# A change to a kernel

A Trainium2 kernel in Tile for eight cores. Each change is traced through the code before it is run; then its result is given, and at the end why.

## The kernel

This version passes the check below.

~~~python
import numpy as np
import concourse.bass as bass
import concourse.tile as tile
from concourse import mybir
F32 = mybir.dt.float32
BF16 = mybir.dt.bfloat16
AF = mybir.ActivationFunctionType
OP = mybir.AluOpType
AX = mybir.AxisListType
SHARD = ("core_a", "core_b", "hbm")
GROUPS = [list(range(8))]
H, DH, D, S, E, FF = 16, 16, 256, 256, 8, 384
CAP = 1024.0
def input_shard_spec():
    return {
        "x": (SHARD, None, None),
        "ctx_1024": (SHARD, None, None),
        "mask_Bx1x1xS2_fk0": (SHARD, None, None, None),
    }
def kernel(tc, ins, outs):
    nc = tc.nc
    out = outs[0]
    x_d = ins["x"][0].rearrange("(t p) d -> p t d", p=128)
    c_d = ins["ctx_1024"][0].rearrange("(t p) d -> p t d", p=128)
    m_d = ins["mask_Bx1x1xS2_fk0"][0, 0]
    par = (np.arange(128) // 16) % 2
    eo_d = nc.inline_tensor(np.stack([1 - par, par], 1).astype(np.float32), name="eo")
    with (
        tc.sbuf_pool(name="w", bufs=1) as wp,
        tc.sbuf_pool(name="s", bufs=1) as sp,
        tc.sbuf_pool(name="r", bufs=3) as rp,
        tc.psum_pool(name="big", bufs=2) as pb,
        tc.psum_pool(name="sm", bufs=4) as ps,
    ):
        x_sb = sp.tile([128, 2, D], BF16, name="x_sb")
        nc.sync.dma_start(out=x_sb[:], in_=x_d)
        c_sb = sp.tile([128, 2, D], BF16, name="c_sb")
        nc.scalar.dma_start(out=c_sb[:], in_=c_d)
        W = {}
        def loadw(n, eng):
            t = wp.tile([128, 2, D], BF16, name=n)
            eng.dma_start(out=t[:], in_=ins["L0_xattn_" + n].rearrange("(k p) n -> p k n", p=128))
            W[n] = t
        def loadb(n, eng):
            t = wp.tile([128, 2], BF16, name=n)
            eng.dma_start(out=t[:], in_=ins["L0_xattn_" + n].rearrange("(k p) -> p k", p=128))
            W[n] = t
        eo = wp.tile([128, 2], F32, name="eo_sb")
        ident = wp.tile([128, 128], BF16, name="ident")
        nc.gpsimd.memset(ident[:], 0.0)
        nc.gpsimd.affine_select(out=ident[:], in_=ident[:], compare_op=OP.not_equal, fill=1.0, base=0,
                                pattern=[[-1, 128]], channel_multiplier=1)
        warm = sp.tile([128, 1], F32, name="warm")
        nc.vector.memset(warm[:], 0.0)
        nc.scalar.activation(warm[:], warm[:], AF.Exp)
        loadw("Wk", nc.sync)
        loadw("Wq", nc.sync)
        mkb = wp.tile([128, 2], BF16, name="mkb")
        nc.gpsimd.dma_start(out=eo[:], in_=eo_d[:, :])
        loadb("bk", nc.gpsimd)
        loadb("bq", nc.gpsimd)
        nc.gpsimd.dma_start(out=mkb[:], in_=m_d.rearrange("o (k p) -> p (o k)", p=128))
        loadw("Wv", nc.sync)
        loadw("Wo", nc.sync)
        loadb("bv", nc.gpsimd)
        bo = wp.tile([128, D], BF16, name="bo")
        nc.sync.dma_start(out=bo[:], in_=ins["L0_xattn_bo"].rearrange("(o n) -> o n", o=1).broadcast_to([128, D]))
        wg = wp.tile([128, 2, E], BF16, name="wg")
        nc.sync.dma_start(out=wg[:], in_=ins["L0_ffn_w_gate"].rearrange("(k p) n -> p k n", p=128))
        fc, pj = [], []
        for e in range(E):
            t = wp.tile([128, 2, 2 * FF], BF16, name=f"fc{e}")
            nc.sync.dma_start(out=t[:], in_=ins["L0_ffn_c_fc"][e].rearrange("(k p) n -> p k n", p=128))
            fc.append(t)
            t = wp.tile([128, 3, D], BF16, name=f"pj{e}")
            nc.sync.dma_start(out=t[:], in_=ins["L0_ffn_c_proj"][e].rearrange("(k p) n -> p k n", p=128))
            pj.append(t)
        mhalf = wp.tile([128, 1], F32, name="mhalf")
        nc.gpsimd.memset(mhalf[:], -0.5)
        ebase = wp.tile([128, E], F32, name="ebase")
        nc.gpsimd.memset(ebase[:], float(np.e))
        ones = wp.tile([128, 128], BF16, name="ones")
        nc.gpsimd.memset(ones[:], 1.0)
        va = sp.tile([128, 2, H, DH + 1], BF16, name="va")
        nc.gpsimd.memset(va[:], 1.0)
        def layernorm(src, dst, tag):
            st = rp.tile([128, nc.vector.BN_STATS_DIM], F32, name="st", tag="st")
            mv = rp.tile([128, 2], F32, name="mv", tag="mv")
            rs = rp.tile([128, 1], F32, name="rs", tag="rs")
            nc.vector.bn_stats(st[:], src)
            nc.vector.bn_aggr(mv[:], st[:])
            nc.gpsimd.tensor_scalar(rs[:], mv[:, 1:2], 1e-5, None, OP.add)
            nc.gpsimd.tensor_tensor(rs[:], rs[:], mhalf[:], OP.pow)
            nc.vector.tensor_scalar(dst, src, mv[:, 0:1], rs[:], OP.subtract, OP.mult)
        xn = sp.tile([128, 2, D], BF16, name="xn")
        layernorm(x_sb[:, 0, :], xn[:, 0, :], "a")
        cT_ps = ps.tile([128, 2, S], BF16, name="cT_ps", tag="sm")
        for t in range(2):
            for k in range(2):
                nc.tensor.transpose(cT_ps[:, k, t * 128 : (t + 1) * 128], c_sb[:, t, k * 128 : (k + 1) * 128], ident[:])
        cT = sp.tile([128, 2, S], BF16, name="cT")
        nc.scalar.copy(cT[:], cT_ps[:])
        def transp(src, dst, eng, bias=None):
            tp = ps.tile([128, 2, 128], BF16, name="tp", tag="sm")
            for k in range(2):
                nc.tensor.transpose(tp[:, k, :], src[:, k * 128 : (k + 1) * 128], ident[:])
            eng(dst, tp[:])
        xnT = [sp.tile([128, 2, 128], BF16, name=f"xnT{t}") for t in range(2)]
        transp(xn[:, 0, :], xnT[0][:], nc.vector.tensor_copy)
        k_ps = ps.tile([128, 2, S], F32, name="k_ps", tag="sm")
        for m in range(2):
            for k in range(2):
                nc.tensor.matmul(k_ps[:, m, :], W["Wk"][:, k, m * 128 : (m + 1) * 128], cT[:, k, :], start=(k == 0), stop=(k == 1))
        bkz = sp.tile([128, 2, 2], F32, name="bkz")
        bqf = sp.tile([128, 2], F32, name="bqf")
        mk = sp.tile([128, 2], F32, name="mk")
        for p_ in range(2):
            nc.gpsimd.tensor_scalar(bkz[:, p_, :], W["bk"][:], eo[:, p_ : p_ + 1], None, OP.mult)
        nc.gpsimd.tensor_copy(bqf[:], W["bq"][:])
        nc.gpsimd.tensor_scalar(mk[:], mkb[:], -1e9, None, OP.mult)
        kz = [sp.tile([128, 2, S], BF16, name=f"kz{i}") for i in range(2)]
        for m in range(2):
            nc.vector.tensor_scalar(kz[0][:, m, :], k_ps[:, m, :], eo[:, 0:1], bkz[:, 0, m : m + 1], OP.mult, OP.add)
            nc.scalar.activation(kz[1][:, m, :], k_ps[:, m, :], AF.Identity, scale=eo[:, 1:2], bias=bkz[:, 1, m : m + 1])
        qT = [sp.tile([128, 2, 128], BF16, name=f"qT{t}") for t in range(2)]
        def qproj(t, engs):
            q_ps = ps.tile([128, 2, 128], F32, name="q_ps", tag="sm")
            for m in range(2):
                for k in range(2):
                    nc.tensor.matmul(q_ps[:, m, :], W["Wq"][:, k, m * 128 : (m + 1) * 128], xnT[t][:, k, :], start=(k == 0), stop=(k == 1))
            for m in range(2):
                if engs[m] is nc.scalar:
                    nc.scalar.activation(qT[t][:, m, :], q_ps[:, m, :], AF.Identity, bias=bqf[:, m : m + 1])
                else:
                    nc.vector.tensor_scalar(qT[t][:, m, :], q_ps[:, m, :], bqf[:, m : m + 1], None, OP.add)
        qproj(0, (nc.vector, nc.scalar))
        lgt, pt = {}, {}
        def logits(t, g, k):
            lg = pb.tile([128, 2, 4, 128], F32, name="lg", tag="big")
            for j in range(4):
                for rr in range(2):
                    r = 2 * g + rr
                    m, pr = j // 2, j % 2
                    sl = slice(32 * r, 32 * r + 32)
                    nc.tensor.matmul(lg[:, rr, j, :], kz[pr][sl, m, k * 128 : (k + 1) * 128], qT[t][sl, m, :], tile_position=(32 * r, 0))
            p = rp.tile([128, 2, 4, 128], BF16, name="p", tag="p", bufs=5)
            nc.scalar.activation(p[:], lg[:], AF.Exp, bias=mk[:, k : k + 1], scale=0.25)
            pt[(t, g, k)] = p
        logits(0, 0, 0)
        logits(0, 0, 1)
        v_ps = ps.tile([128, 2, D], F32, name="v_ps", tag="sm")
        for t in range(2):
            for k in range(2):
                nc.tensor.matmul(v_ps[:, t, :], cT[:, k, t * 128 : (t + 1) * 128], W["Wv"][:, k, :], start=(k == 0), stop=(k == 1))
            nc.vector.tensor_copy(va[:, t, :, 0:DH], v_ps[:, t, :].rearrange("p (h d) -> p h d", h=H))
        layernorm(x_sb[:, 1, :], xn[:, 1, :], "b")
        transp(xn[:, 1, :], xnT[1][:], nc.vector.tensor_copy)
        qproj(1, (nc.vector, nc.vector))
        bvf = sp.tile([128, 2], F32, name="bvf")
        nc.gpsimd.tensor_copy(bvf[:], W["bv"][:])
        xb = sp.tile([128, 2, D], F32, name="xb")
        for t in range(2):
            nc.gpsimd.tensor_tensor(xb[:, t, :], x_sb[:, t, :], bo[:], OP.add)
        o_t = {}
        def av(t, g):
            if g == 0:
                o_t[t] = ps.tile([128, H, DH + 1], F32, name="o_ps", tag="sm")
            for rr in range(2):
                for j in range(4):
                    h = 8 * (j // 2) + 2 * (2 * g + rr) + j % 2
                    for k in range(2):
                        nc.tensor.matmul(o_t[t][:, h, :], pt[(t, g, k)][:, rr, j, :], va[:, k, h, :], start=(k == 0), stop=(k == 1))
        x2 = [sp.tile([128, D], F32, name=f"x2_{t}") for t in range(2)]
        hT = [sp.tile([128, 2, 128], BF16, name=f"hT{t}") for t in range(2)]
        ok = [sp.tile([128, H], BF16, name=f"ok{t}") for t in range(2)]
        wt = [sp.tile([128, E], F32, name=f"wt{t}") for t in range(2)]
        sel = [sp.tile([128, E], BF16, name=f"sel{t}") for t in range(2)]
        def finish_attn(t):
            o_ps = o_t[t]
            rc = sp.tile([128, H, 1], F32, name=f"rc{t}")
            nc.vector.reciprocal(rc[:], o_ps[:, :, DH : DH + 1])
            at = sp.tile([128, H, DH], BF16, name=f"at{t}")
            nc.vector.tensor_tensor(at[:], o_ps[:, :, 0:DH], rc[:].broadcast_to([128, H, DH]), OP.mult)
            tp = ps.tile([128, 2, 128], BF16, name="tp", tag="sm")
            atT = sp.tile([128, 2, 128], BF16, name=f"atT{t}")
            atf = at[:].rearrange("p h d -> p (h d)")
            for k in range(2):
                nc.tensor.transpose(tp[:, k, :], atf[:, k * 128 : (k + 1) * 128], ident[:])
            for k in range(2):
                nc.vector.tensor_scalar(atT[:, k, :], tp[:, k, :], bvf[:, k : k + 1], None, OP.add)
            w_ps = ps.tile([128, D], F32, name="w_ps", tag="sm")
            for k in range(2):
                nc.tensor.matmul(w_ps[:], atT[:, k, :], W["Wo"][:, k, :], start=(k == 0), stop=(k == 1))
            nc.vector.tensor_tensor(x2[t][:], w_ps[:], xb[:, t, :], OP.add)
            x2n = sp.tile([128, D], BF16, name=f"x2n{t}")
            layernorm(x2[t][:], x2n[:], f"c{t}")
            transp(x2n[:], hT[t][:], nc.vector.tensor_copy)
            okt = sp.tile([128, H], F32, name=f"okt{t}")
            rcf = rc[:].rearrange("p h o -> p (h o)")
            nc.gpsimd.tensor_scalar(okt[:], rcf, 1e-30, None, OP.is_ge)
            nc.gpsimd.tensor_scalar(rcf, rcf, 1e30, None, OP.is_le)
            nc.gpsimd.tensor_tensor(ok[t][:], okt[:], rcf, OP.mult)
        def gate(t):
            g_ps = ps.tile([128, E], F32, name="g_ps", tag="sm")
            for k in range(2):
                nc.tensor.matmul(g_ps[:], hT[t][:, k, :], wg[:, k, :], start=(k == 0), stop=(k == 1))
            gl = sp.tile([128, E], F32, name=f"gl{t}")
            top = sp.tile([128, 8], F32, name=f"top{t}")
            ex = sp.tile([128, E], F32, name=f"ex{t}")
            sm = sp.tile([128, 1], F32, name=f"sm{t}")
            nc.vector.tensor_copy(gl[:], g_ps[:])
            nc.vector.max(top[:], gl[:])
            nc.gpsimd.tensor_scalar(ex[:], gl[:], top[:, 0:1], None, OP.subtract)
            nc.gpsimd.tensor_tensor(ex[:], ebase[:], ex[:], OP.pow)
            nc.gpsimd.tensor_scalar(sel[t][:], gl[:], top[:, 1:2], None, OP.is_ge)
            nc.vector.reduce_sum(sm[:], ex[:], axis=AX.X)
            nc.vector.reciprocal(sm[:], sm[:])
            nc.vector.scalar_tensor_tensor(wt[t][:], ex[:], sm[:], sel[t][:], OP.mult, OP.mult)
        hs, acc = {}, {}
        def up(t, e):
            hp = pb.tile([128, 2, 512], F32, name="hp", tag="big")
            for j in range(6):
                o_ = hp[:, j // 3, (j % 3) * 128 : (j % 3 + 1) * 128]
                for k in range(2):
                    nc.tensor.matmul(o_, fc[e][:, k, j * 128 : (j + 1) * 128], hT[t][:, k, :], start=(k == 0), stop=(k == 1))
            sl = rp.tile([128, 384], BF16, name="sl", tag="sl", bufs=3)
            nc.scalar.activation(sl[:], hp[:, 0, 0:384], AF.Silu)
            hh = rp.tile([128, 384], BF16, name="hh", tag="hh", bufs=5)
            nc.vector.tensor_tensor(hh[:], hp[:, 1, 0:384], sl[:], OP.mult)
            hs[(t, e)] = hh
        res = [sp.tile([128, D], BF16, name=f"res{t}") for t in range(2)]
        def down(t, e):
            hh = hs.pop((t, e))
            yp = ps.tile([128, D], F32, name="yp", tag="sm")
            for j in range(3):
                nc.tensor.matmul(yp[:], hh[:, j * 128 : (j + 1) * 128], pj[e][:, j, :], start=(j == 0), stop=(j == 2))
            src = acc.get(t, x2[t])
            dst = res[t] if e == E - 1 else rp.tile([128, D], F32, name="acc", tag="acc", bufs=3)
            nc.vector.scalar_tensor_tensor(dst[:], yp[:], wt[t][:, e : e + 1], src[:], OP.mult, OP.add)
            acc[t] = dst
        every = [sp.tile([128, 8, D], BF16, name=f"every{t}") for t in range(2)]
        def send(t):
            with tc.collective(replica_groups=GROUPS, shared_outs=[every[t][:]], sems=1) as cc:
                (recv,) = cc.sems
                inc = cc.remote_dma_broadcast_einops(every[t][:], res[t][:], remote_sem=recv, repeat="R p f -> S p R f")
                cc.wait_inc(recv, inc, acquire=[every[t][:]])
            nc.sync.dma_start(out=out.rearrange("r (t p) d -> p t r d", p=128)[:, t], in_=every[t][:])
        logits(0, 1, 0)
        logits(0, 1, 1)
        av(0, 0)
        logits(1, 0, 0)
        av(0, 1)
        logits(1, 0, 1)
        finish_attn(0)
        gate(0)
        logits(1, 1, 0)
        av(1, 0)
        logits(1, 1, 1)
        LAG = 3
        up(0, 0)
        av(1, 1)
        finish_attn(1)
        gate(1)
        units = [(t, e) for t in range(2) for e in range(E)]
        for i in range(1, 2 * E + LAG):
            if i < 2 * E:
                up(*units[i])
            if i >= LAG:
                down(*units[i - LAG])
                if units[i - LAG] == (0, E - 1):
                    send(0)
        send(1)
~~~

## The check

Each version is built for the chip and then run in the instruction-level simulator with its race detector on. The run must end, and the outputs must be finite and agree with the reference within bounds. A version can fail by a data race, a semaphore race, a deadlock, NaN or inf, wrong values, a read of memory that it has not written, or a refusal by the build. The simulator fills memory that was never written with NaN and refuses most reads of bytes that still belong to an earlier tile. Tile gives a tile its slot at its first write; tiles of one tag take their slots in the order in which the code first writes them, while other ready work may be reordered; a deadlock over slots is found when the kernel is built.

## Change 1, to the kernel above

~~~diff
--- before.py
+++ after.py
@@ -23,8 +23,6 @@
     x_d = ins["x"][0].rearrange("(t p) d -> p t d", p=128)
     c_d = ins["ctx_1024"][0].rearrange("(t p) d -> p t d", p=128)
     m_d = ins["mask_Bx1x1xS2_fk0"][0, 0]
-    par = (np.arange(128) // 16) % 2
-    eo_d = nc.inline_tensor(np.stack([1 - par, par], 1).astype(np.float32), name="eo")
     with (
         tc.sbuf_pool(name="w", bufs=1) as wp,
         tc.sbuf_pool(name="s", bufs=1) as sp,
@@ -50,19 +48,30 @@
         nc.gpsimd.memset(ident[:], 0.0)
         nc.gpsimd.affine_select(out=ident[:], in_=ident[:], compare_op=OP.not_equal, fill=1.0, base=0,
                                 pattern=[[-1, 128]], channel_multiplier=1)
+        mhalf = wp.tile([128, 1], F32, name="mhalf")
+        nc.gpsimd.memset(mhalf[:], -0.5)
+        nc.vector.memset(eo[:, 0:1], 0.0)
+        for r in range(4):
+            nc.vector.memset(eo[32 * r : 32 * r + 16, 0:1], 1.0)
+        nc.vector.tensor_scalar(eo[:, 1:2], eo[:, 0:1], -1.0, 1.0, OP.mult, OP.add)
+        ebase = wp.tile([128, E], F32, name="ebase")
+        nc.vector.memset(ebase[:], float(np.e))
+        ones = wp.tile([128, 128], BF16, name="ones")
+        nc.vector.memset(ones[:], 1.0)
+        va = sp.tile([128, 2, H, DH + 1], BF16, name="va")
+        nc.vector.memset(va[:], 1.0)
         warm = sp.tile([128, 1], F32, name="warm")
         nc.vector.memset(warm[:], 0.0)
         nc.scalar.activation(warm[:], warm[:], AF.Exp)
         loadw("Wk", nc.sync)
         loadw("Wq", nc.sync)
         mkb = wp.tile([128, 2], BF16, name="mkb")
-        nc.gpsimd.dma_start(out=eo[:], in_=eo_d[:, :])
-        loadb("bk", nc.gpsimd)
-        loadb("bq", nc.gpsimd)
-        nc.gpsimd.dma_start(out=mkb[:], in_=m_d.rearrange("o (k p) -> p (o k)", p=128))
+        loadb("bk", nc.sync)
+        loadb("bq", nc.sync)
+        nc.sync.dma_start(out=mkb[:], in_=m_d.rearrange("o (k p) -> p (o k)", p=128))
         loadw("Wv", nc.sync)
         loadw("Wo", nc.sync)
-        loadb("bv", nc.gpsimd)
+        loadb("bv", nc.sync)
         bo = wp.tile([128, D], BF16, name="bo")
         nc.sync.dma_start(out=bo[:], in_=ins["L0_xattn_bo"].rearrange("(o n) -> o n", o=1).broadcast_to([128, D]))
         wg = wp.tile([128, 2, E], BF16, name="wg")
@@ -75,22 +84,13 @@
             t = wp.tile([128, 3, D], BF16, name=f"pj{e}")
             nc.sync.dma_start(out=t[:], in_=ins["L0_ffn_c_proj"][e].rearrange("(k p) n -> p k n", p=128))
             pj.append(t)
-        mhalf = wp.tile([128, 1], F32, name="mhalf")
-        nc.gpsimd.memset(mhalf[:], -0.5)
-        ebase = wp.tile([128, E], F32, name="ebase")
-        nc.gpsimd.memset(ebase[:], float(np.e))
-        ones = wp.tile([128, 128], BF16, name="ones")
-        nc.gpsimd.memset(ones[:], 1.0)
-        va = sp.tile([128, 2, H, DH + 1], BF16, name="va")
-        nc.gpsimd.memset(va[:], 1.0)
         def layernorm(src, dst, tag):
             st = rp.tile([128, nc.vector.BN_STATS_DIM], F32, name="st", tag="st")
             mv = rp.tile([128, 2], F32, name="mv", tag="mv")
             rs = rp.tile([128, 1], F32, name="rs", tag="rs")
             nc.vector.bn_stats(st[:], src)
             nc.vector.bn_aggr(mv[:], st[:])
-            nc.gpsimd.tensor_scalar(rs[:], mv[:, 1:2], 1e-5, None, OP.add)
-            nc.gpsimd.tensor_tensor(rs[:], rs[:], mhalf[:], OP.pow)
+            nc.gpsimd.scalar_tensor_tensor(rs[:], mv[:, 1:2], 1e-5, mhalf[:], OP.add, OP.pow)
             nc.vector.tensor_scalar(dst, src, mv[:, 0:1], rs[:], OP.subtract, OP.mult)
         xn = sp.tile([128, 2, D], BF16, name="xn")
         layernorm(x_sb[:, 0, :], xn[:, 0, :], "a")
@@ -119,9 +119,12 @@
         nc.gpsimd.tensor_copy(bqf[:], W["bq"][:])
         nc.gpsimd.tensor_scalar(mk[:], mkb[:], -1e9, None, OP.mult)
         kz = [sp.tile([128, 2, S], BF16, name=f"kz{i}") for i in range(2)]
-        for m in range(2):
-            nc.vector.tensor_scalar(kz[0][:, m, :], k_ps[:, m, :], eo[:, 0:1], bkz[:, 0, m : m + 1], OP.mult, OP.add)
-            nc.scalar.activation(kz[1][:, m, :], k_ps[:, m, :], AF.Identity, scale=eo[:, 1:2], bias=bkz[:, 1, m : m + 1])
+        def kevac(c):
+            cs = slice(c * 128, (c + 1) * 128)
+            for m in range(2):
+                nc.vector.tensor_scalar(kz[0][:, m, cs], k_ps[:, m, cs], eo[:, 0:1], bkz[:, 0, m : m + 1], OP.mult, OP.add)
+                nc.scalar.activation(kz[1][:, m, cs], k_ps[:, m, cs], AF.Identity, scale=eo[:, 1:2], bias=bkz[:, 1, m : m + 1])
+        kevac(0)
         qT = [sp.tile([128, 2, 128], BF16, name=f"qT{t}") for t in range(2)]
         def qproj(t, engs):
             q_ps = ps.tile([128, 2, 128], F32, name="q_ps", tag="sm")
@@ -147,6 +150,7 @@
             nc.scalar.activation(p[:], lg[:], AF.Exp, bias=mk[:, k : k + 1], scale=0.25)
             pt[(t, g, k)] = p
         logits(0, 0, 0)
+        kevac(1)
         logits(0, 0, 1)
         v_ps = ps.tile([128, 2, D], F32, name="v_ps", tag="sm")
         for t in range(2):
@@ -225,48 +229,62 @@
                     nc.tensor.matmul(o_, fc[e][:, k, j * 128 : (j + 1) * 128], hT[t][:, k, :], start=(k == 0), stop=(k == 1))
             sl = rp.tile([128, 384], BF16, name="sl", tag="sl", bufs=3)
             nc.scalar.activation(sl[:], hp[:, 0, 0:384], AF.Silu)
-            hh = rp.tile([128, 384], BF16, name="hh", tag="hh", bufs=5)
+            hh = rp.tile([128, 384], BF16, name="hh", tag="hh", bufs=7)
             nc.vector.tensor_tensor(hh[:], hp[:, 1, 0:384], sl[:], OP.mult)
             hs[(t, e)] = hh
-        res = [sp.tile([128, D], BF16, name=f"res{t}") for t in range(2)]
-        def down(t, e):
-            hh = hs.pop((t, e))
-            yp = ps.tile([128, D], F32, name="yp", tag="sm")
+        res = {(t, d): sp.tile([128, n], BF16, name=f"res{t}{d}") for t, d, n in ((0, 0, D), (1, 0, 128), (1, 1, 128))}
+        every = {k: sp.tile([128, 8, v.shape[1]], BF16, name=f"every{k[0]}{k[1]}") for k, v in res.items()}
+        def down(t, e, d0=0, n=D):
+            hh = hs[(t, e)]
+            yp = ps.tile([128, n], F32, name="yp", tag="sm")
             for j in range(3):
-                nc.tensor.matmul(yp[:], hh[:, j * 128 : (j + 1) * 128], pj[e][:, j, :], start=(j == 0), stop=(j == 2))
-            src = acc.get(t, x2[t])
-            dst = res[t] if e == E - 1 else rp.tile([128, D], F32, name="acc", tag="acc", bufs=3)
-            nc.vector.scalar_tensor_tensor(dst[:], yp[:], wt[t][:, e : e + 1], src[:], OP.mult, OP.add)
-            acc[t] = dst
-        every = [sp.tile([128, 8, D], BF16, name=f"every{t}") for t in range(2)]
-        def send(t):
-            with tc.collective(replica_groups=GROUPS, shared_outs=[every[t][:]], sems=1) as cc:
+                nc.tensor.matmul(yp[:], hh[:, j * 128 : (j + 1) * 128], pj[e][:, j, d0 : d0 + n], start=(j == 0), stop=(j == 2))
+            key = (t, d0 // 128)
+            src = acc.get(key)
+            src = x2[t][:, d0 : d0 + n] if src is None else src[:]
+            dst = res[key] if e == E - 1 else rp.tile([128, n], F32, name="acc", tag=f"acc{key}", bufs=2)
+            nc.vector.scalar_tensor_tensor(dst[:], yp[:], wt[t][:, e : e + 1], src, OP.mult, OP.add)
+            acc[key] = dst
+        def send(t, d):
+            r, ev = res[(t, d)], every[(t, d)]
+            n = r.shape[1]
+            with tc.collective(replica_groups=GROUPS, shared_outs=[ev[:]], sems=1) as cc:
                 (recv,) = cc.sems
-                inc = cc.remote_dma_broadcast_einops(every[t][:], res[t][:], remote_sem=recv, repeat="R p f -> S p R f")
-                cc.wait_inc(recv, inc, acquire=[every[t][:]])
-            nc.sync.dma_start(out=out.rearrange("r (t p) d -> p t r d", p=128)[:, t], in_=every[t][:])
+                inc = cc.remote_dma_broadcast_einops(ev[:], r[:], remote_sem=recv, repeat="R p f -> S p R f")
+                cc.wait_inc(recv, inc, acquire=[ev[:]])
+            nc.sync.dma_start(out=out.rearrange("r (t p) d -> p t r d", p=128)[:, t, :, d * 128 : d * 128 + n], in_=ev[:])
         logits(0, 1, 0)
         logits(0, 1, 1)
         av(0, 0)
         logits(1, 0, 0)
+        logits(1, 0, 1)
         av(0, 1)
-        logits(1, 0, 1)
         finish_attn(0)
         gate(0)
         logits(1, 1, 0)
+        logits(1, 1, 1)
         av(1, 0)
-        logits(1, 1, 1)
         LAG = 3
         up(0, 0)
         av(1, 1)
         finish_attn(1)
         gate(1)
         units = [(t, e) for t in range(2) for e in range(E)]
+        late = 4
         for i in range(1, 2 * E + LAG):
             if i < 2 * E:
                 up(*units[i])
             if i >= LAG:
-                down(*units[i - LAG])
-                if units[i - LAG] == (0, E - 1):
-                    send(0)
-        send(1)
+                t, e = units[i - LAG]
+                if t == 0:
+                    down(t, e)
+                    if e == E - 1:
+                        send(0, 0)
+                else:
+                    down(1, e, 0, 128)
+                    if e < E - late:
+                        down(1, e, 128, 128)
+        send(1, 0)
+        for e in range(E - late, E):
+            down(1, e, 128, 128)
+        send(1, 1)
~~~

### Trace

1. The hunks in order.
   - The inline `eo_d` tensor goes.
   - `mhalf`, `ebase`, `ones` and `va` are set earlier, the last three now by VectorE. `eo` is built by memsets and one `tensor_scalar`.
   - The loads of `bk`, `bq`, `mkb`, `bv` move from gpsimd to sync.
   - `layernorm` fuses add and pow into one gpsimd `scalar_tensor_tensor`.
   - The `kz` evacuation is split by column half (`kevac`), and half 1 comes after `logits(0,0,0)`.
   - `hh` goes to 7 buffers. `res`, `every` and `acc` are keyed by (t, d). `down` takes a column range. There are three sends.
   - `logits(1,0,1)` and `logits(1,1,1)` each move ahead of an `av`.
   - The second column half of the last four t=1 downs comes after `send(1, 0)`.

2. Does `eo` keep its values? Old column 0 was `1 - (p // 16) % 2`: 1 on partitions 0-15, 32-47, 64-79, 96-111. New: memset 0 on column 0, then `eo[32 * r : 32 * r + 16, 0:1]` to 1 for r = 0..3, the same rows. Column 1 is `-1*col0 + 1`, which is 1 on the other rows. Start partitions 0, 32, 64, 96 with 16 rows are ordinary VectorE operands in SBUF. The tile object `eo` is made just before `ident`, so the name exists. The overlapping writes and the read by `tensor_scalar` are on one engine; the Trainium skill's VectorE page warns that queue order alone does not make such a read safe, but these are tile accesses, so Tile records the dependency and adds the wait. Both columns are written before `bkz` and `kevac` read them.

3. Is each constant written before use? `mhalf` is memset before `layernorm` is called, `ebase` before `gate`. `va` is filled with 1.0 before `v_ps` copies into `va[:, t, :, 0:DH]`, so column 16 stays 1.0 for the denominators. `ones` has no reader. VectorE may write SBUF in bf16.

4. Can the moved loads go by sync? The Trainium skill's DMA page allows a cast only from GpSimd, so the source dtype matters. `loadb` writes BF16 tiles; `bo`, a bias of the same layer, was already loaded to BF16 through `nc.sync`, as were the weights and `x`. The mask's dtype is not printed; its target `mkb` is BF16 and is then scaled into the F32 `mk`, which fits a bf16 source. This stays a small residue. Descriptor counts: [128, 2] with 2-byte runs is 256 runs over 16 engines, 16 data descriptors each, far under 65,535. The destination's partition is dim 0. The readers wait on tile dependencies, whichever queue issues.

5. Is the fused statistic the same? `scalar_tensor_tensor(rs, mv[:,1:2], 1e-5, mhalf, OP.add, OP.pow)` gives (var + 1e-5) ** -0.5. The operand order agrees with the VectorE form in `down`: `yp`, scalar, `src`, MULT, ADD. All operands are [128,1] F32 in SBUF, with no PSUM access from gpsimd. Gpsimd already ran both pow and add here; whether it takes the fused form at build the Trainium skill does not say, and no printed line forbids it.

6. Does any logits call read an unwritten `kz` half? `logits(t,g,k)` reads `kz[pr][sl, m, k*128:(k+1)*128]`. `kevac(0)` writes columns 0-127 for m = 0, 1 in both `kz` tiles; `logits(0,0,0)` reads only those. `kevac(1)` writes 128-255 before `logits(0,0,1)`. All later calls follow both. `k_ps` is 2*256*4 = 2048 bytes, one bank; VectorE and ScalarE both read it, and Tile serialises two engines on one bank.

7. Does holding `k_ps` longer block tag `sm` with 4 slots? First writes run cT_ps, tp, k_ps, q_ps, v_ps, tp, q_ps, o_ps. `v_ps` can take the slot of `cT_ps`, which is freed by the copy to `cT`. `k_ps` ends at `kevac(1)`, which needs only `k_ps`, `eo` and `bkz`. No cycle.

8. Do the reordered logits exhaust tag `p` (5 slots)? Order: 000, 001, 010, 011, 100, 101, 110, 111. The 6th needs 000 released, by `av(0,0)`, earlier in code. The 7th needs 001, by the same `av`. The 8th needs 010, by `av(0,1)`, which precedes `logits(1,1,1)`. Tag `big` has two slots: each `lg` needs only the exp two back. Exp of 101 waits for `av(0,0)`, whose PE work needs p 000, p 001 and `va`, none of them behind 101. `hp` of `up(0,0)` needs exp of 110, and that closes too.

9. Do the delayed downs starve `hh` (7 slots)? Unit i takes the slot of unit i-7. Unit 7 needs unit 0, consumed at i=3. Unit 15 needs unit 8, that is (1,0), both of whose halves run at i=11, since e=0 < 4. Units 12-15 are held to the end, and no 17th unit is written. `hs` without pop keeps only a Python reference; release goes by accessors.

10. Is the accumulation chain right? Key (1,1): e=0..3 in the loop, 4..7 after `send(1, 0)`. At e=0 `acc.get` gives None, so `src` is `x2[1][:, 128:256]`. At e=5 `src` is the tile of e=4, and `dst` takes the slot of e=3, already read by e=4: two buffers suffice. At e=7 `dst` is `res[(1,1)]`, [128,128], matching `yp` with n=128. Key (1,0) finishes inside the loop at i=18; key (0,0) with n=256 finishes at i=10, then `send(0, 0)`. `pj[e][:, j, d0:d0+n]` covers 0-127 and 128-255. Each `yp` begins with start at j=0 in its own bank.

11. Do the sends cover the output without conflict? (0,0) writes d 0:256 for t=0; (1,0) writes 0:128 and (1,1) 128:256 for t=1, so the ranges are disjoint. Source `ev` is [128, 8, n], the slice [128, 8, n]. Each collective has its own `every` tile, `res` tile and `recv`, and `wait_inc` acquires `ev` before the out DMA. All cores issue the three in one order, and `send(1, 0)` depends on nothing from `send(1, 1)`, so no core waits on a later send. `every` totals 4096+2048+2048 = 8192 bytes, as before.

12. Remaining residues are build acceptance of the gpsimd fused operation and the mask's dtype on sync. The riskiest new access is the late half's read of `hh` for units 12-15 after the loop, closed by `bufs=7` and unit 15 needing only unit 8. The `kz` halves are closed by `kevac(1)` standing before `logits(0, 0, 1)`. The forecast is a pass.

Verdict before the run: it passes the check (chance of passing: 83 in 100).

### Result

The version was refused by the build.

~~~text
ValueError: I-194: Engine Pool is invalid for TensorScalarPtr instruction. Must be DVE. A scalar_tensor_tensor runs only on the Vector engine (DVE), and the compiler refuses the program. Use nc.vector.scalar_tensor_tensor
~~~

## Trying a fix

Step 5 left open whether gpsimd takes the fused form. I-194 answers it: Pool, which is `nc.gpsimd`, is invalid, because the fused add and pow in `layernorm` needs DVE. Splitting that line into the former `tensor_scalar` and `tensor_tensor` keeps the arithmetic on Pool; every other printed `scalar_tensor_tensor` uses `nc.vector`.

~~~diff
--- before.py
+++ after.py
@@ -91,5 +91,6 @@
             nc.vector.bn_stats(st[:], src)
             nc.vector.bn_aggr(mv[:], st[:])
-            nc.gpsimd.scalar_tensor_tensor(rs[:], mv[:, 1:2], 1e-5, mhalf[:], OP.add, OP.pow)
+            nc.gpsimd.tensor_scalar(rs[:], mv[:, 1:2], 1e-5, None, OP.add)
+            nc.gpsimd.tensor_tensor(rs[:], rs[:], mhalf[:], OP.pow)
             nc.vector.tensor_scalar(dst, src, mv[:, 0:1], rs[:], OP.subtract, OP.mult)
         xn = sp.tile([128, 2, D], BF16, name="xn")
~~~

Both replacement instructions passed in the kernel before the change, and the early memset of `mhalf` still precedes them. No tile, slot or byte is added; the value stays (var + 1e-5) ** -0.5. The build stopped at the first `layernorm`, so later faults could be hidden: the three sends and the split `down` remain untested. The slot counts for `p`, `hh` and `acc` close on recount, so a pass is likely. Chance of passing: 88 in 100.

The patched version passed the check.

The run confirms that the split removes the refusal and that the rest of the change passes together with it; no hunk was tested alone, and the patched version was not run on a chip. The patch cures the fault for the check. It gives up the fusion in `layernorm`. The forecast's "The build stopped at the first `layernorm`" is a guess, since the message names no call.

## Why change 1 failed

The rule that decides the case comes from the message: "A scalar_tensor_tensor runs only on the Vector engine (DVE)". It goes by the instruction and its engine, so shapes, dtypes, slots and ordering play no part. Before the change, `layernorm` sent gpsimd a `tensor_scalar` and a `tensor_tensor`, neither of them the refused form. The message's own route, the fused form on `nc.vector` with `OP.pow`, was not run.

On a chip. The build refuses this version, so no program exists and nothing reaches a chip.

The trace in hindsight. Step 5 went wrong. It reached the right line and asked the right question, whether gpsimd takes the fused form at build, then let it go with "no printed line forbids it". It took Pool support for add and for pow in separate instructions as leave for the fused one. The printed code gave a warning: both earlier `scalar_tensor_tensor` calls, in `gate` and `down`, stand on `nc.vector`, and `layernorm` spent two gpsimd instructions where one might have done. That is a hint, not a proof. Step 12 listed the point as a residue yet forecast a pass.

Step 8 holds: the sixth `p` tile needs only `av(0, 0)`, which reads nothing that stands behind `logits(1, 0, 1)`. Step 4 inferred the mask's dtype; the patched version keeps that sync load and passes, so the load is accepted. The slot counts of step 9 and the column ranges of steps 10 and 11 recount correctly.

To carry over. When a change fuses two gpsimd instructions into one, check that the fused instruction exists on that engine; support for each ALU operation separately does not show it, and `scalar_tensor_tensor` is refused on Pool.
